# A change to a kernel

A Trainium2 kernel in raw Bass for eight cores. Each change is traced through the code before it is run; then its result is given, and at the end why.

## The inputs

From the reference program:

~~~python
kernel_name = 'mk_seq_preln_d1_jaxref_4096_63f434'
def setup_inputs(seed: int = 0):
    np.random.seed(seed)
    _w = jnp.asarray
    def _L0_attn_setup():
        import jax, jax.numpy as jnp
        import numpy as np
        HIDDEN = 4096
        NHQ = 32
        NHKV = 8
        HEAD_DIM = HIDDEN // NHQ
        THETA = 10000.0
        def _rope(x, theta_base):
            b, h, s, d = x.shape
            inv_freq = 1.0 / theta_base ** (jnp.arange(0, d, 2, dtype=jnp.float32)[:d // 2] / d)
            freqs = jnp.arange(s, dtype=jnp.float32)[:, None] * inv_freq[None, :]
            cos = jnp.cos(freqs).astype(x.dtype)
            sin = jnp.sin(freqs).astype(x.dtype)
            x1, x2 = (x[..., :d // 2], x[..., d // 2:])
            return jnp.concatenate([x1 * cos - x2 * sin, x2 * cos + x1 * sin], axis=-1)
        key = jax.random.key(seed)
        ks = jax.random.split(key, 5)
        std = 1.0 / np.sqrt(HIDDEN)
        x = jax.random.normal(ks[0], (2, 2048, HIDDEN), dtype=jnp.float32)
        Wq = jax.random.normal(ks[1], (HIDDEN, HIDDEN), dtype=jnp.float32) * std
        Wk = jax.random.normal(ks[2], (HIDDEN, NHKV * HEAD_DIM), dtype=jnp.float32) * std
        Wv = jax.random.normal(ks[3], (HIDDEN, NHKV * HEAD_DIM), dtype=jnp.float32) * std
        Wo = jax.random.normal(ks[4], (HIDDEN, HIDDEN), dtype=jnp.float32) * std
        return {'x': x, 'Wq': Wq, 'Wk': Wk, 'Wv': Wv, 'Wo': Wo}
    _L0_attn_in = _L0_attn_setup()
    def _L0_ffn_setup():
        import jax, jax.numpy as jnp
        import numpy as np
        LORA_R = 16
        SCALE = 16.0 / np.sqrt(16.0)
        NUM_EXPERTS = 4
        TOP_K = 2
        IN_F = 4096
        OUT_F = 4096
        key = jax.random.key(seed)
        k_x, k_a, k_b, k_r = jax.random.split(key, 4)
        x = jax.random.normal(k_x, (2, 2048, IN_F), dtype=jnp.float32)
        A = jax.random.normal(k_a, (NUM_EXPERTS, LORA_R, IN_F), dtype=jnp.float32) * (1.0 / np.sqrt(IN_F))
        B = jax.random.normal(k_b, (NUM_EXPERTS, OUT_F, LORA_R), dtype=jnp.float32) * 0.02
        Wr = jax.random.normal(k_r, (NUM_EXPERTS, IN_F), dtype=jnp.float32) * 0.02
        return {'x': x, 'A': A, 'B': B, 'Wr': Wr}
    _L0_ffn_in = _L0_ffn_setup()
    _d = {
        "L0_attn_x": _L0_attn_in["x"],
        "L0_attn_Wq": _L0_attn_in["Wq"],
        "L0_attn_Wk": _L0_attn_in["Wk"],
        "L0_attn_Wv": _L0_attn_in["Wv"],
        "L0_attn_Wo": _L0_attn_in["Wo"],
        "L0_ffn_A": _L0_ffn_in["A"],
        "L0_ffn_B": _L0_ffn_in["B"],
        "L0_ffn_Wr": _L0_ffn_in["Wr"],
    }
    _x0 = _d["L0_attn_x"]
    _d["L0_attn_x"] = jax.random.normal(jax.random.fold_in(jax.random.key(seed), 1), (8, 2048, 4096), dtype=_x0.dtype)
    del _x0
    return _d
~~~

## The kernel

This version passes the check below. Parts that the changes do not touch are left out, as marked.

~~~python
import numpy as np
import ml_dtypes
import concourse.bass as bass
import concourse.mybir as mybir
from concourse.bass_utils import run_bass_kernel_spmd
BFNP = ml_dtypes.bfloat16
F32 = mybir.dt.float32
F32R = mybir.dt.float32r
BF16 = mybir.dt.bfloat16
AX = mybir.AxisListType.X
OP = mybir.AluOpType
AF = mybir.ActivationFunctionType
NEG_SHIFT = -16.0
EPS = 1e-5
D = 4096
S = 2048
NCH = D // 128
NKV = 8
NG = 4
NT = S // 128
NE = 4
R = 16
ER = NE * R
EW = ER + NE + 1
SCL = float(1.0 / np.sqrt(128.0))
GQ = (1, 2, 3, 0)
TILES = tuple(4 * g + jl for g in range(NG) for jl in (3, 2, 1, 0))
STEPS = [(tp, j, i) for tp, j in enumerate(TILES) for i in range(j + 1)]
NSTEP = len(STEPS)
ENDS = [sum(j + 1 for j in TILES[:tp + 1]) - 1 for tp in range(NT)]
ONES_AT = {ENDS[tp] + 3: tp for tp in range(NT)}
OUT_AT = {ENDS[tp] + 5: tp for tp in range(NT)}
NTICK = NSTEP + 5
def stage_units(k):
    q = [(k, "Q", h, g) for h in range(4) for g in GQ]
    if k == 0:
        return [(k, c, 0, g) for g in range(NG) for c in "KV"] + q
    return q + [(k, c, 0, g) for c in "KV" for g in range(NG)]
UNITS = [u for k in range(NKV) for u in stage_units(k)]
NU = len(UNITS)
UNIT_NO = {u: n for n, u in enumerate(UNITS)}
ROPED = [u for u in UNITS if u[1] != "V"]
ROPE_NO = {u: n for n, u in enumerate(ROPED)}
HEADS = []
for u in UNITS:
    if u[:3] not in HEADS:
        HEADS.append(u[:3])
HEAD_NO = {hd: n for n, hd in enumerate(HEADS)}
FIRST_UNIT = {hd: min(n for n, u in enumerate(UNITS) if u[:3] == hd) for hd in HEADS}
FINAL_UNIT = {hd: max(n for n, u in enumerate(UNITS) if u[:3] == hd) for hd in HEADS}
NBLK = 4 * len(HEADS)
def ropes_ready(k, g):
    need = [(k, "K", 0, gg) for gg in range(g + 1)] + [(k, "Q", h, g) for h in range(4)]
    return max(ROPE_NO[u] for u in need) + 1
def adds_of(tp):
    return max(1, TILES[tp])
ADDS_THROUGH = [sum(adds_of(t) for t in range(tp + 1)) for tp in range(NT)]
ADDS_STAGE = ADDS_THROUGH[-1]
def adds_at(step):
    k, s = divmod(step, NSTEP)
    tp, j, i = STEPS[s]
    before = ADDS_THROUGH[tp] - adds_of(tp)
    return k * ADDS_STAGE + before + max(1, i)
def blk_slot(b):
    return b if b < 8 else (b - 8) % 7
def blk_fill(b):
    return sum(1 for x in range(b + 1) if blk_slot(x) == blk_slot(b))
def unit_ticks(n):
    k, pos = divmod(n, 24)
    if n < 24 or (n < NU and pos >= 16):
        return 0, 0, 0
    if n < NU:
        return k - 1, NTICK * pos // 16, NTICK * (pos + 1) // 16
    u = n - NU
    first = 0 if u == 0 else min(NTICK, 16 + 5 * (u - 1))
    return 7, first, min(NTICK, 16 + 5 * u)
def by_dve(n):
    return 2 + n % 2
def evacs_dve(n):
    return sum(by_dve(m) for m in range(n))
def evacs_act(n):
    return 4 * n - evacs_dve(n)
NH = 39
NW = 3
NOUT = 8
NPU = NG * 32
def deltas_in(u):
    g, j = divmod(u, 32)
    if g == 0 or j < 2 or j > 10:
        return range(0)
    a = 0 if j == 2 else 2 + 4 * (j - 3)
    return range((g - 1) * 32 + a, (g - 1) * 32 + min(32, 2 + 4 * (j - 2)))
def build_program():
    nc = bass.Bass("TRN2", target_bir_lowering=False)
    x_d = nc.dram_tensor("x", [S, D], F32, kind="ExternalInput").ap()
    xt_d = nc.dram_tensor("xt", [NG, 32, 128, 512], F32, kind="ExternalInput").ap()
    wqkv_d = nc.dram_tensor("wqkv", [NKV, 6, 128, D], F32, kind="ExternalInput").ap()
    wo_d = nc.dram_tensor("wo", [32, 128, D], F32, kind="ExternalInput").ap()
    awr_d = nc.dram_tensor("awr", [128, NCH * EW], F32, kind="ExternalInput").ap()
    bcat_d = nc.dram_tensor("bcat", [128, D // 2], F32, kind="ExternalInput").ap()
    cost_d = nc.dram_tensor("cost", [128, S], F32, kind="ExternalInput").ap()
    sint_d = nc.dram_tensor("sint", [128, S], F32, kind="ExternalInput").ap()
    iden_d = nc.dram_tensor("iden", [128, 128], BF16, kind="ExternalInput").ap()
    idenf_d = nc.dram_tensor("idenf", [EW, EW], F32, kind="ExternalInput").ap()
    tri_d = nc.dram_tensor("tri", [128, 128], BF16, kind="ExternalInput").ap()
    out_d = nc.dram_tensor("out", [NG, 32, 128, 512], F32, kind="ExternalOutput").ap()
    wos_d = nc.dram_tensor("wos", [32, 128, D], BF16, kind="Internal").ap()
    ao_d = nc.dram_tensor("aod", [NG, 128, 28 * 512], BF16, kind="Internal").ap()
    backing_h = nc.sbuf_tensor("backing", [128, 212800], mybir.dt.uint8).__enter__()
    base_addr = nc.lookup_mloc(backing_h).addr
    def at(name, cols, dtype, off):
        size = 2 if dtype == BF16 else 4
        assert off + cols * size <= 212800 and off % 4 == 0
        return nc.alloc_sbuf_tensor_at(name, [128, cols], dtype, offset=base_addr + off)
    XQ = 131072
    EO = XQ + 28672
    KO = EO + 4096
    TO = KO + 8192
    WR = TO + 16384
    ES = WR + 14336
    RC = ES + 4096
    TT = RC + 2048
    CO = TT + 2048
# ... lines 124 to 133 left out
    kt = at("kt", S, BF16, KO)
    vt = at("vt", S, BF16, KO + 4096)
    cost = at("cost_sb", S, F32, TO)
    sint = at("sint_sb", S, F32, TO + 8192)
# ... lines 138 to 140 left out
    rcp = [at(f"rcp{i}", 512, F32, ES + 2048 * i) for i in range(3)]
    tb = [at(f"t{i}", 512, BF16, TT + 1024 * i) for i in range(2)]
    onesf = at("onesf", 128, F32, TT)
    iden = at("iden_sb", 128, BF16, CO)
    tri = at("tri_sb", 128, BF16, CO + 256)
    onesr = at("onesr", 128, F32R, CO + 512)
# ... lines 147 to 157 left out
    h_off = ([28672, 30720] + [32768 + 2048 * i for i in range(16)]
             + [65536 + 8192 + 2048 * i for i in range(12)]
             + [3 * 32768 + 28672, 3 * 32768 + 30720] + [WR + 2048 * i for i in range(7)])
    h_free = ([UNIT_NO[(7, "V", 0, 0)]] * 2 + [UNIT_NO[(7, "V", 0, 1)]] * 16
              + [UNIT_NO[(7, "V", 0, 2)]] * 12 + [NU - 1] * 9)
    h = [at(f"h{i}", 512, F32, o) for i, o in enumerate(h_off)]
    wob = [at(f"wo{i}", D, BF16, o) for i, o in enumerate([TO, TO + 8192, 65536])]
    AQ = XQ + 4096
    awr = at("awr_sb", NCH * EW, BF16, AQ)
    shift = at("shift", 512, F32, AQ + 4416)
    ssq = at("ssq", 512, F32, AQ + 4416 + 2048)
    sq = at("sq", 512, F32, AQ + 4416 + 4096)
    dring = [at("d0", 512, BF16, AQ + 4416 + 6144), at("d1", 512, BF16, TT), at("d2", 512, BF16, TT + 1024)]
    csum = at("csum", EW, F32, AQ + 4416 + 7168)
    idenf = at("idenf_sb", EW, F32, AQ + 4416 + 7168 + 288)
    bcat = at("bcat_sb", D // 2, BF16, EO)
    midsb = at("midsb", 512, F32, KO)
    gcm = at("gcm", 272, F32, KO + 2048)
    gtmp = at("gtmp", 272, F32, KO + 3136)
    gmidT = at("gmidT", 512, BF16, KO + 4224)
    gmid = at("gmid", 256, BF16, KO + 5248)
    gsm = at("gsm", 128, F32, KO + 5760)
    bank = [nc.psum_tensor(f"bank{i}", [128, 512], F32).__enter__()[:, :] for i in range(8)]
    pbank, sbank, obank = bank[0:2], bank[2:4], bank[4:6]
    nbank, mbank = bank[6], bank[7]
    def obank_no(t):
        return (4, 5, 7)[t % NT % 3] if t < 7 * NT else 4 + t % 2
    def obank_of(t):
        return bank[obank_no(t)]
    def obank_before(t):
        return max([x for x in range(max(0, t - NT), t) if obank_no(x) == obank_no(t)], default=-1)
    lnbank = [b.bitcast(BF16) for b in bank[2:6]]
    mbank_bf = mbank.bitcast(BF16)
    dbank = bank[2:6]
    def sem(name):
        return nc.semaphore(name).__enter__()
    s_iden, s_tri, s_idf, s_xh = sem("iden_in"), sem("tri_in"), sem("idenf_in"), sem("x0_half_in")
    s_cos = [sem(f"cos{g}_in") for g in range(NG)]
    s_sin = [sem(f"sin{g}_in") for g in range(NG)]
    s_awr, s_bcat = sem("awr_in"), sem("bcat_in")
    s_x = [sem(f"x{i}_in") for i in range(4)]
    s_w = [sem(f"w{i}_in") for i in range(8)]
    s_conv = [sem(f"wo_kept{i}") for i in range(4)]
    s_aod = [sem(f"ao{g}_kept") for g in range(NG)]
    s_aol = [sem(f"ao{i}_in") for i in range(2)]
    s_wol = [sem(f"wo{i}_in") for i in range(NW)]
    s_xl = [sem(f"xt{i}_in") for i in range(NOUT)]
    s_out = [sem(f"out{i}_done") for i in range(NOUT)]
    s_cv, s_bn, s_ag, s_nm = sem("consts"), sem("bnstats"), sem("bnaggr"), sem("nmean_done")
    s_ln1, s_rs, s_xn = sem("lnvar"), sem("negmr_done"), sem("normed")
    s_tp, s_evd, s_eva = sem("tile_transposed"), sem("xnT_by_dve"), sem("xnT_by_act")
    s_prj, s_blk = sem("unit_done"), sem("block_used")
    s_rr, s_rope = sem("rope_products"), sem("rope_done")
    s_vT, s_vtp, s_ve = sem("vT_evac"), sem("v_transposed"), sem("v_evac")
    s_sc, s_ex, s_tri_v, s_pv, s_es = (sem("scores_done"), sem("exp_done"), sem("tri_done"),
                                       sem("pv_done"), sem("rowsum_add"))
    s_n, s_ln, s_rcp, s_ao = sem("rowsum_bcast"), sem("rowsum_ln"), sem("rowsum_rcp"), sem("ao_done")
    s_wo, s_h, s_hb = sem("wo_unit_done"), sem("resid_done"), sem("h0_cast")
    s_shm, s_sh, s_d = sem("shift_mm"), sem("shift_done"), sem("d_done")
    s_sq, s_ss = sem("square_done"), sem("square_sum")
    s_mid, s_me, s_st, s_cs, s_csd = (sem("mid_mm"), sem("mid_evac"), sem("token_stats"),
                                      sem("colsum_mm"), sem("colsum_evac"))
    s_gv, s_gr, s_gx, s_gt, s_gte = (sem("gate_ops"), sem("rstd2_done"), sem("gate_exp"),
                                     sem("gmidT_mm"), sem("gmidT_evac"))
    s_dl, s_la = sem("delta_mm"), sem("delta_add")
    def qhead(k, g, hh, p0=0, p1=128):
        return qslot[(k % 2, g)][p0:p1, hh * 512:(hh + 1) * 512]
    def qtile(k, g, jl):
        return qslot[(k % 2, g)][:, :].rearrange("p (h t) -> p h t", t=512)[
            :, :, jl * 128:(jl + 1) * 128]
    def heads4(ap):
        return ap.rearrange("p (h q) -> p h q", q=128)
    def xchunk(g, ci):
        if g == NG - 1:
            return xnT[:, g * NCH * 512:(g + 1) * NCH * 512].rearrange(
                "p (j c) -> p j c", j=4)[:, :, ci * 128:(ci + 1) * 128]
        return heads4(xnT[:, (g * NCH + ci) * 512:(g * NCH + ci + 1) * 512])
    def xnT_place(n, q):
        g, jl = divmod(n, 4)
        if g == NG - 1:
            c0 = g * NCH * 512 + jl * D + q * 1024
            return heads4(xnT[:, c0:c0 + 1024])
        return xnT[:, (g * NCH + q * 8) * 512:(g * NCH + q * 8 + 8) * 512].rearrange(
            "p (a t) -> p a t", t=512)[:, :, jl * 128:(jl + 1) * 128]
    def x_fill(n):
        return (n % 4, n // 4 + 1) if n < 12 else ((0, 4), (1, 4), (3, 4), (0, 5))[n - 12]
    def xs_half(n, half):
        if n == 14:
            return xsn[3][:, (4096 if half else 6144) + 0:(6144 if half else 8192)]
        return xsn[x_fill(n)[0]][:, half * 2048:(half + 1) * 2048]
    GATE_OPS = 18
    def tensor_program(e):
        def tile_transposes(n, q):
            src = xs_half(n, q // 2)
            e.wait_ge(s_xn, 2 * n + 2 if n == 14 else 2 * n + q // 2 + 1)
            if n and q < by_dve(n - 1):
                e.wait_ge(s_evd, evacs_dve(n - 1) + q + 1)
            elif n:
                e.wait_ge(s_eva, evacs_act(n - 1) + q - by_dve(n - 1) + 1)
            for c in range(8):
                m = nc.tensor.transpose(lnbank[q][:, c * 128:(c + 1) * 128],
                                        src[:, (q % 2 * 8 + c) * 128:(q % 2 * 8 + c + 1) * 128],
                                        iden[:, :])
            m.then_inc(s_tp, 1)
        def score(step):
            k, s = divmod(step, NSTEP)
            tp, j, i = STEPS[s]
            g, jl = divmod(j, 4)
            if tp % 4 == 0 and i == 0:
                e.wait_ge(s_rope, ropes_ready(k, g))
            if step >= 2:
                e.wait_ge(s_ex, step - 1)
            nc.tensor.matmul(heads4(sbank[step % 2]), kt[:, i * 128:(i + 1) * 128],
                             qtile(k, g, jl), start=True, stop=True).then_inc(s_sc, 1)
        def values(step):
            k, s = divmod(step, NSTEP)
            tp, j, i = STEPS[s]
            t = k * NT + tp
            if i == 0 and obank_before(t) >= 0:
                e.wait_ge(s_ao, obank_before(t) + 1)
            if i == 0 and tp == 2 and t < 7 * NT:
                e.wait_ge(s_ve, 4 * k + 4)
            if i == 0 and tp % 4 == 0:
                e.wait_ge(s_ve, k * 4 + j // 4 + 1)
            e.wait_ge(s_ex, step + 1)
            if i == j:
                e.wait_ge(s_tri_v, t + 1)
            nc.tensor.matmul(obank_of(t), vt[:, i * 128:(i + 1) * 128], ering[step % 4][:, :],
                             start=(i == 0), stop=(i == j)).then_inc(s_pv, 1)
        def row_sums(t):
            k, tp = divmod(t, NT)
            e.wait_ge(s_es, k * ADDS_STAGE + ADDS_THROUGH[tp])
            if t:
                e.wait_ge(s_ln, t)
            nc.tensor.matmul(nbank, onesr[:, :], esum[t % 3][:, :],
                             start=True, stop=True).then_inc(s_n, 1)
        def tick(k, s):
            if s < NSTEP:
                score(k * NSTEP + s)
            if s in ONES_AT:
                row_sums(k * NT + ONES_AT[s])
            if 3 <= s < NSTEP + 3:
                values(k * NSTEP + s - 3)
        def v_transposes(n):
            k, c, hh, g = UNITS[n]
            nv = k * 4 + g
            e.wait_ge(s_vT, nv + 1)
            if nv:
                e.wait_ge(s_ve, nv)
            if k and c == "V" and g == 0:
                e.wait_ge(s_ao, k * NT)
            for a in range(4):
                m = nc.tensor.transpose(mbank_bf[:, a * 128:(a + 1) * 128],
                                        tb[nv % 2][:, a * 128:(a + 1) * 128], iden[:, :])
            m.then_inc(s_vtp, 1)
        def tick_slots(n, span):
            k, a, b = unit_ticks(n)
            at_mm = {}
            for x in range(a, b):
                at_mm.setdefault((2 * (x - a) + 1) * span // (2 * (b - a)), []).append(x)
            return k, at_mm
        def bank_free(n):
            if n < 2:
                return
            u = UNITS[n - 2]
            if u[1] == "V":
                e.wait_ge(s_vT, u[0] * 4 + u[3] + 1)
            else:
                e.wait_ge(s_rr, 3 * (ROPE_NO[u] + 1))
        def delta_pair(d):
            g, j = divmod(d, 32)
            if d % 32 == 0:
                e.wait_ge(s_gte, g + 1)
            if d == 0:
                e.wait_ge(s_bcat, 16)
            if d >= 4:
                e.wait_ge(s_la, d - 2)
            block = slice((j // 2) * 128, (j // 2 + 1) * 128)
            nc.tensor.matmul(dbank[d % 4], bcat[0:64, block], gmidT[0:64, :],
                             start=True, stop=True).then_inc(s_dl, 1)
            nc.tensor.matmul(dbank[d % 4 + 1], bcat[64:128, block], gmidT[64:128, :],
                             start=True, stop=True).then_inc(s_dl, 1)
        def mid_product(u):
            g, j = divmod(u, 32)
            e.wait_ge(s_d, u + 1)
            if u == 0:
                e.wait_ge(s_awr, 16)
            nc.tensor.matmul(mbank[0:EW, :], awr[:, j * EW:(j + 1) * EW], dring[u % 3][:, :],
                             start=(j == 0), stop=(j == 31)).then_inc(s_mid, 1)
        def shift_product(g):
            e.wait_ge(s_hb, g + 1)
            if g == 0:
                e.wait_ge(s_ve, 4 * NKV)
            else:
                e.wait_ge(s_me, g)
            nc.tensor.matmul(mbank, onesb[:, :], dring[(g * 32) % 3][:, :],
                             start=True, stop=True).then_inc(s_shm, 1)
        def column_sums():
            e.wait_ge(s_ln, NKV * NT)
            for ci in range(NCH):
                m = nc.tensor.matmul(nbank[:, 0:EW], onesb[:, :], awr[:, ci * EW:(ci + 1) * EW],
                                     start=(ci == 0), stop=(ci == NCH - 1))
            m.then_inc(s_cs, 1)
        def token_stats(g):
            e.wait_ge(s_me, g + 1)
            e.wait_ge(s_ss, 31 * (g + 1))
            if g == 0:
                e.wait_ge(s_csd, 1)
                e.wait_ge(s_idf, 16)
            else:
                e.wait_ge(s_gv, GATE_OPS * g)
            for t in range(4):
                nc.tensor.transpose(nbank[:, t * EW:(t + 1) * EW],
                                    midsb[0:EW, t * 128:(t + 1) * 128], idenf[0:EW, 0:EW])
            for t in range(4):
                m = nc.tensor.matmul(nbank[:, 4 * EW + t:4 * EW + t + 1],
                                     ssq[:, t * 128:(t + 1) * 128], onec[:, 0:1],
                                     start=True, stop=True)
            m.then_inc(s_st, 1)
        def gmid_transposes(g):
            e.wait_ge(s_gv, GATE_OPS * (g + 1))
            if g == 0:
                e.wait_ge(s_ex, NKV * NSTEP)
            else:
                e.wait_ge(s_la, g * 32)
            for p0 in (0, 64):
                for t in range(4):
                    m = nc.tensor.matmul(dbank[3][p0:p0 + 64, t * 128:(t + 1) * 128],
                                         gmid[:, t * 64:(t + 1) * 64], iden[:, :],
                                         start=True, stop=True)
            m.then_inc(s_gt, 1)
        e.wait_ge(s_iden, 16)
# ... lines 390 to 392 left out
        for n, (k, c, hh, g) in enumerate(UNITS):
            hd = HEAD_NO[(k, c, hh)]
            first, final = n == FIRST_UNIT[(k, c, hh)], n == FINAL_UNIT[(k, c, hh)]
            ka, at_mm = tick_slots(n, 32)
            bank_free(n)
            if k == 0 and c == "K":
                e.wait_ge(s_evd, evacs_dve(4 * g + 4))
                e.wait_ge(s_eva, evacs_act(4 * g + 4))
            for ci in range(NCH):
                b = 4 * hd + ci // 8
                if first and ci % 8 == 0:
                    e.wait_ge(s_w[blk_slot(b)], 16 * blk_fill(b))
                m = nc.tensor.matmul(heads4(pbank[n % 2]),
                                     wblk[blk_slot(b)][:, (ci % 8) * 128:(ci % 8 + 1) * 128],
                                     xchunk(g, ci), start=(ci == 0), stop=(ci == NCH - 1))
                if ci == NCH - 1:
                    m.then_inc(s_prj, 1)
                elif final and ci % 8 == 7:
                    m.then_inc(s_blk, 1)
                for s in at_mm.get(ci, ()):
                    tick(ka, s)
                if ci % 4 == 3 and n < 6:
                    tile_transposes(4 + 2 * n + ci // 16, ci % 16 // 4)
                if ci == 15 and n and UNITS[n - 1][1] == "V":
                    v_transposes(n - 1)
        for u in range(NPU):
            g, j = divmod(u, 32)
            ka, at_mm = tick_slots(NU + u, 27 if u == 0 else 32)
            dl = list(deltas_in(u))
            if u >= 2:
                e.wait_ge(s_h, u - 1)
            else:
                bank_free(NU + u)
            if j == 0:
                e.wait_ge(s_aol[g % 2], 16 * (g // 2 + 1))
            e.wait_ge(s_wol[u % NW], 16 * (u // NW + 1))
            for ci in range(NCH):
                if j == 0 and ci == 28:
                    e.wait_ge(s_ao, 7 * NT + 4 * (g + 1))
                src = aoT[g % 2][:, ci * 512:(ci + 1) * 512] if ci < 28 else qhead(7, g, ci - 28)
                m = nc.tensor.matmul(pbank[u % 2], wob[u % NW][:, ci * 128:(ci + 1) * 128], src,
                                     start=(ci == 0), stop=(ci == NCH - 1))
                if ci == NCH - 1:
                    m.then_inc(s_wo, 1)
                for s in at_mm.get(ci, ()):
                    tick(ka, s)
                if u == 0 and ci == 15:
                    v_transposes(NU - 1)
                if ci == 13 and len(dl) == 4:
                    delta_pair(dl[0])
                if ci == 29 and len(dl):
                    delta_pair(dl[-2])
                if ci == 6 and j == 1 and g:
                    token_stats(g - 1)
                if ci == 8 and j == 2:
                    mid_product(u - 2)
                if ci == 12 and j == 2 and g:
                    gmid_transposes(g - 1)
                if ci == 16 and j == 1:
                    shift_product(g)
                if ci == 24 and u and j != 1:
                    mid_product(u - 1)
            if u == 31:
                column_sums()
        mid_product(NPU - 1)
        token_stats(NG - 1)
        gmid_transposes(NG - 1)
        for d in range(96, 128, 2):
            delta_pair(d)
    def scalar_program(e):
        def normalise(n, between):
# ... lines 464 to 472 left out
            e.wait_ge(s_nm, n + 1)
            nc.scalar.activation(negmr[p], nmean[p], AF.Identity, scale=rstd[p]).then_inc(s_rs, 1)
            e.wait_ge(s_rs, n + 1)
            a = 1 if n == 14 else 0
            nc.scalar.activation(xs_half(n, a), xs[b][:, a * 2048:(a + 1) * 2048], AF.Identity,
                                 bias=negmr[p], scale=rstd[p]).then_inc(s_xn, 1)
            between()
            e.wait_ge(s_xn, 2 * n + 1)
            nc.scalar.activation(xs_half(n, 1 - a), xs[b][:, (1 - a) * 2048:(2 - a) * 2048],
                                 AF.Identity, bias=negmr[p], scale=rstd[p]).then_inc(s_xn, 1)
        def evac_xnT(n):
            for q in range(by_dve(n), 4):
                e.wait_ge(s_tp, 4 * n + q + 1)
                nc.scalar.activation(xnT_place(n, q), heads4(lnbank[q]), AF.Identity).then_inc(s_eva, 1)
        def evac_vT(n):
            k, c, hh, g = UNITS[n]
            nv = k * 4 + g
            e.wait_ge(s_prj, n + 1)
            if k == 0:
                e.wait_ge(s_rope, ROPE_NO[(0, "K", 0, g)] + 1)
            else:
                e.wait_ge(s_rope, ROPE_NO[(k, "K", 0, NG - 1)] + 1)
            if nv >= 2:
                e.wait_ge(s_vtp, nv - 1)
            nc.scalar.activation(tb[nv % 2][:, :], pbank[n % 2], AF.Identity).then_inc(s_vT, 1)
        def evac_v(n):
            k, c, hh, g = UNITS[n]
            nv = k * 4 + g
            e.wait_ge(s_vtp, nv + 1)
            if k:
                e.wait_ge(s_pv, k * NSTEP)
            nc.scalar.activation(vt[:, g * 512:(g + 1) * 512], mbank_bf[:, 0:512],
                                 AF.Identity).then_inc(s_ve, 1)
        def exponentials(step):
            e.wait_ge(s_sc, step + 1)
            if step >= 4:
                e.wait_ge(s_pv, step - 3)
                e.wait_ge(s_es, adds_at(step - 4))
            nc.scalar.activation(ering[step % 4][:, :], sbank[step % 2], AF.Exp,
                                 bias=cvals[:, 3:4], scale=cvals[:, 2:3]).then_inc(s_ex, 1)
        def inverse_sums(t):
            e.wait_ge(s_n, t + 1)
            nc.scalar.activation(rcp[t % 3][:, :], nbank, AF.Ln).then_inc(s_ln, 1)
            e.wait_ge(s_ln, t + 1)
            nc.scalar.activation(rcp[t % 3][:, :], rcp[t % 3][:, :], AF.Exp, scale=-1.0).then_inc(s_rcp, 1)
        def tick(k, s):
            if s < NSTEP:
                exponentials(k * NSTEP + s)
            if s in ONES_AT:
                inverse_sums(k * NT + ONES_AT[s])
        def square(u):
            g, j = divmod(u, 32)
            e.wait_ge(s_d, u + 1)
            if j == 0:
                if g:
                    e.wait_ge(s_st, g)
                else:
                    e.wait_ge(s_aod[1], 16 * 7)
                nc.scalar.activation(ssq[:, :], dring[u % 3][:, :], AF.Square).then_inc(s_sq, 1)
                return
            if 31 * g + j - 1 >= 1:
                e.wait_ge(s_ss, 31 * g + j - 1)
            nc.scalar.activation(sq[:, :], dring[u % 3][:, :], AF.Square).then_inc(s_sq, 1)
        def evac_mid(g):
            e.wait_ge(s_mid, 32 * (g + 1))
            if g:
                e.wait_ge(s_st, g)
            nc.scalar.activation(midsb[0:EW, :], mbank[0:EW, :], AF.Identity).then_inc(s_me, 1)
        def gate_rows(g):
            e.wait_ge(s_gv, GATE_OPS * g + 4)
            nc.scalar.activation(gsm[:, 16:20], gsm[:, 12:16], AF.Ln,
                                 bias=cvals[:, 0:1]).then_inc(s_gr, 1)
            e.wait_ge(s_gr, 2 * g + 1)
            nc.scalar.activation(gsm[:, 20:24], gsm[:, 16:20], AF.Exp,
                                 scale=cvals[:, 1:2]).then_inc(s_gr, 1)
            e.wait_ge(s_gv, GATE_OPS * g + 13)
            nc.scalar.activation(gsm[:, 64:80], gsm[:, 48:64], AF.Exp).then_inc(s_gx, 1)
        def evac_gmidT(g):
            e.wait_ge(s_gt, g + 1)
            if g:
                e.wait_ge(s_dl, 32 * g)
            nc.scalar.activation(gmidT[:, :], dbank[3], AF.Identity).then_inc(s_gte, 1)
        e.wait_ge(s_cv, 8)
        nc.scalar.activation(small[:, 17:18], onec, AF.Ln)
        for n in range(NT):
            def between(n=n):
                if n:
                    evac_xnT(n - 1)
            normalise(n, between)
            if n in (8, 12):
                evac_vT(UNIT_NO[(0, "V", 0, (n - 8) // 4)])
            if n in (9, 13):
                evac_v(UNIT_NO[(0, "V", 0, (n - 9) // 4)])
        evac_xnT(NT - 1)
        evac_vT(UNIT_NO[(0, "V", 0, 2)])
        evac_v(UNIT_NO[(0, "V", 0, 2)])
        evac_vT(UNIT_NO[(0, "V", 0, 3)])
        for n in range(8, NU):
            k, a, b = unit_ticks(n)
            half = (a + b) // 2
            for s in range(a, half):
                tick(k, s)
            if UNITS[n - 1][1] == "V":
                evac_v(n - 1)
            for s in range(half, b):
                tick(k, s)
            if UNITS[n][1] == "V":
                evac_vT(n)
        for u in range(NPU):
            g, j = divmod(u, 32)
            k, a, b = unit_ticks(NU + u)
            early = (a + b) // 2 if u == 0 else min(b, a + 2)
            for s in range(a, early):
                tick(k, s)
            if u == 0:
                evac_v(NU - 1)
            if j == 2:
                square(u - 2)
            if u and j != 1:
                square(u - 1)
            for s in range(early, b):
                tick(k, s)
            if g and j == 0:
                evac_mid(g - 1)
            if g and j == 1:
                gate_rows(g - 1)
            if g and j == 2:
                evac_gmidT(g - 1)
        square(NPU - 1)
        evac_mid(NG - 1)
        gate_rows(NG - 1)
        evac_gmidT(NG - 1)
    def vector_program(e):
        def stats(n):
            p = n % 2
            b, fill = x_fill(n)
            if n:
                e.wait_ge(s_x[b], 16 * fill)
# ... lines 611 to 618 left out
            e.wait_ge(s_bn, 8 * (n + 1))
            if n >= 2:
                e.wait_ge(s_rs, n - 1)
            nc.vector.bn_aggr(agg[p], bst[:, :]).then_inc(s_ag, 1)
            e.wait_ge(s_ag, n + 1)
            nc.vector.tensor_scalar(nmean[p], agg[p][:, 0:1], -1.0, 0.0,
                                    OP.mult, OP.add).then_inc(s_nm, 1)
        def evac_xnT(n, q):
            e.wait_ge(s_tp, 4 * n + q + 1)
            nc.vector.tensor_copy(xnT_place(n, q), heads4(lnbank[q])).then_inc(s_evd, 1)
        def rope(n):
            k, c, hh, g = UNITS[n]
            no = ROPE_NO[UNITS[n]]
            p = pbank[n % 2]
            c0 = g * 512
            e.wait_ge(s_prj, n + 1)
            if k == 0 and c == "K":
                e.wait_ge(s_cos[g], 16)
                e.wait_ge(s_sin[g], 16)
            if no:
                e.wait_ge(s_rope, no)
            if k == 0 and c == "K" and g:
                e.wait_ge(s_vtp, g)
            elif (k == 0 and hh == 0 and g == GQ[0]) or (k and c == "Q" and hh == 0 and g == GQ[0]):
                e.wait_ge(s_vtp, 4 * k if k else 4)
            nc.vector.tensor_tensor(tb[0][:, :], p, cost[:, c0:c0 + 512], OP.mult).then_inc(s_rr, 1)
            nc.vector.tensor_tensor(tb[1][0:64, :], p[64:128, :], sint[64:128, c0:c0 + 512],
                                    OP.mult).then_inc(s_rr, 1)
            nc.vector.tensor_tensor(tb[1][64:128, :], p[0:64, :], sint[0:64, c0:c0 + 512],
                                    OP.mult).then_inc(s_rr, 1)
            if c == "K":
                dst = kt[:, c0:c0 + 512]
                if k:
                    e.wait_ge(s_sc, k * NSTEP)
            else:
                dst = qhead(k, g, hh)
                if g == 0 and k:
                    e.wait_ge(s_aod[0], 16 * k)
                elif g and k >= 2:
                    e.wait_ge(s_aod[g], 16 * (k - 1))
            e.wait_ge(s_rr, 3 * (no + 1))
            nc.vector.tensor_tensor(dst, tb[0][:, :], tb[1][:, :], OP.add).then_inc(s_rope, 1)
        def accumulate(step):
            k, s = divmod(step, NSTEP)
            tp, j, i = STEPS[s]
            t = k * NT + tp
            er = ering[step % 4]
            e.wait_ge(s_ex, step + 1)
# ... lines 667 to 673 left out
            if i <= 1 and t >= 3:
                e.wait_ge(s_ao, t - 2)
            if i == 0:
                nc.vector.tensor_copy(esum[t % 3][:, :], er[:, :]).then_inc(s_es, 1)
# ... lines 678 to 684 left out
        def attention_out(t):
            k, tp = divmod(t, NT)
            g, jl = divmod(TILES[tp], 4)
            e.wait_ge(s_rcp, t + 1)
            e.wait_ge(s_pv, k * NSTEP + ENDS[tp] + 1)
            nc.vector.tensor_tensor(qtile(k, g, jl), heads4(obank_of(t)), heads4(rcp[t % 3][:, :]),
                                    OP.mult).then_inc(s_ao, 1)
        def tick(k, s):
            if s in OUT_AT:
                attention_out(k * NT + OUT_AT[s])
            if s < NSTEP:
                accumulate(k * NSTEP + s)
        def residual(u):
            hs = h[u % NH]
            e.wait_ge(s_xl[u % NOUT], 16 * (u // NOUT + 1))
            e.wait_ge(s_wo, u + 1)
            nc.vector.tensor_tensor(hs[:, :], pbank[u % 2], hs[:, :], OP.add).then_inc(s_h, 1)
        def cast_first(g):
            u = g * 32
            e.wait_ge(s_h, u + 1)
            if u >= 3:
                e.wait_ge(s_mid, u - 2)
                e.wait_ge(s_sq, u - 2)
            else:
                e.wait_ge(s_aod[1], 16 * 7)
                e.wait_ge(s_aod[2], 16 * 7)
                e.wait_ge(s_aod[3], 16 * 7)
            nc.vector.tensor_copy(dring[u % 3][:, :], h[u % NH][:, :]).then_inc(s_hb, 1)
        def shift_copy(g):
            e.wait_ge(s_shm, g + 1)
            nc.vector.tensor_copy(shift[:, :], mbank).then_inc(s_sh, 1)
            e.wait_ge(s_sh, g + 1)
        def centre(u):
            e.wait_ge(s_h, u + 1)
            if u >= 3:
                e.wait_ge(s_mid, u - 2)
                e.wait_ge(s_sq, u - 2)
            elif u:
                e.wait_ge(s_vtp, 4 * NKV)
            nc.vector.tensor_tensor(dring[u % 3][:, :], h[u % NH][:, :], shift[:, :],
                                    OP.subtract).then_inc(s_d, 1)
        def gates(g):
            n0 = GATE_OPS * g
            mt = nbank[:, 0:4 * EW].rearrange("p (t v) -> p t v", v=EW)
            cm = gcm[:, :].rearrange("p (t v) -> p t v", v=EW - 1)
            tm = gtmp[:, :].rearrange("p (t v) -> p t v", v=EW - 1)
            lg = cm[:, :, ER:ER + NE]
            sums = [128, 4, EW - 1]
            four = [128, 4, NE]
            def row(c):
                return gsm[:, c:c + 4]
            def row3(c, shape):
                return row(c).unsqueeze(2).broadcast_to(shape)
            def grid(c):
                return gsm[:, c:c + 16].rearrange("p (t v) -> p t v", v=NE)
            e.wait_ge(s_st, g + 1)
            if g == 0:
                e.wait_ge(s_csd, 1)
            nc.vector.tensor_scalar(row(0).unsqueeze(2), mt[:, :, EW - 1:EW], 1.0 / D, 0.0,
                                    OP.mult, OP.add).then_inc(s_gv, 1)
            nc.vector.tensor_scalar(row(4), nbank[:, 4 * EW:4 * EW + 4], 1.0 / D, 0.0,
# ... lines 746 to 786 left out
        def add_delta(d):
            hs = h[d % NH]
            e.wait_ge(s_dl, d + 1)
            nc.vector.tensor_tensor(hs[:, :], dbank[d % 4], hs[:, :], OP.add).then_inc(s_la, 1)
# ... lines 791 to 799 left out
        e.wait_ge(s_cv, 8)
        for n in range(NT):
            stats(n)
            if n:
                for q in range(by_dve(n - 1)):
                    evac_xnT(n - 1, q)
            if n in (6, 10, 14):
                rope(UNIT_NO[(0, "K", 0, (n - 6) // 4)])
        for q in range(by_dve(NT - 1)):
            evac_xnT(NT - 1, q)
        rope(UNIT_NO[(0, "K", 0, 3)])
        e.wait_ge(s_tri, 16)
        for n in range(8, NU):
            k, a, b = unit_ticks(n)
            for s in range(a, b):
                tick(k, s)
            if UNITS[n][1] != "V":
                rope(n)
        for u in range(NPU):
            g, j = divmod(u, 32)
            k, a, b = unit_ticks(NU + u)
            for s in range(a, b):
                tick(k, s)
# ... lines 823 to 841 left out
    def sync_program(e):
        def load_x(n):
            b, fill = x_fill(n)
            if n >= 4:
                prev = max(m for m in range(n) if x_fill(m)[0] == b)
                e.wait_ge(s_tp, 4 * (prev + 1))
            if n == 0:
                e.dma_start(xs[0][:, 0:2048], x_d[0:128, 0:2048]).then_inc(s_xh, 16)
                e.dma_start(xs[0][:, 2048:4096], x_d[0:128, 2048:4096]).then_inc(s_x[0], 16)
                return
            e.dma_start(xs[b][:, :], x_d[n * 128:(n + 1) * 128, :]).then_inc(s_x[b], 16)
        def load_tables(g):
            cols = slice(g * 512, (g + 1) * 512)
            e.dma_start(cost[:, cols], cost_d[:, cols]).then_inc(s_cos[g], 16)
            e.dma_start(sint[:, cols], sint_d[:, cols]).then_inc(s_sin[g], 16)
        def load_wo(u):
            buf = u % NW
            if u == 0:
                e.wait_ge(s_rope, len(ROPED))
                for i in range(4):
                    e.wait_ge(s_conv[i], 16 * 32)
            elif u == 2:
                e.wait_ge(s_prj, UNIT_NO[(7, "V", 0, 2)] + 1)
            elif u >= NW:
                e.wait_ge(s_wo, u - NW + 1)
            e.dma_start(wob[buf][:, :], wos_d[u % 32:u % 32 + 1, :, :]).then_inc(s_wol[buf], 16)
        def load_ao(g):
            if g == 0:
                e.wait_ge(s_prj, UNIT_NO[(7, "V", 0, 0)] + 1)
            elif g == 1:
                e.wait_ge(s_prj, NU)
            else:
                e.wait_ge(s_wo, 32 * (g - 1))
            e.wait_ge(s_aod[g], 16 * 7)
            e.dma_start(aoT[g % 2][:, :], ao_d[g:g + 1, :, :]).then_inc(s_aol[g % 2], 16)
        def load_xt(u):
            g, j = divmod(u, 32)
            if u < NH:
                e.wait_ge(s_prj, h_free[u] + 1)
            else:
                e.wait_ge(s_out[(u - NH) % NOUT], 16 * ((u - NH) // NOUT + 1))
            if u >= NOUT:
                e.wait_ge(s_h, u - NOUT + 1)
            e.dma_start(h[u % NH][:, :], xt_d[g:g + 1, j:j + 1, :, :]).then_inc(s_xl[u % NOUT], 16)
        def store(d):
            g, j = divmod(d, 32)
            e.wait_ge(s_la, d + 1)
            if d >= NOUT:
                e.wait_ge(s_out[d % NOUT], 16 * (d // NOUT))
            e.dma_start(out_d[g:g + 1, j:j + 1, :, :], h[d % NH][:, :]).then_inc(s_out[d % NOUT], 16)
        load_x(0)
        e.dma_start(iden[:, :], iden_d[:, :]).then_inc(s_iden, 16)
        e.dma_start(tri[:, :], tri_d[:, :]).then_inc(s_tri, 16)
        for n in range(1, 4):
            load_x(n)
        for n in range(4, NT):
            load_x(n)
            if n % 4 == 0:
                load_tables(n // 4 - 1)
        load_tables(NG - 1)
        for k in range(7):
            for g in range(NG):
                e.wait_ge(s_ao, k * NT + 4 * (g + 1))
                e.dma_start(ao_d[g:g + 1, :, k * 2048:(k + 1) * 2048],
                            qslot[(k % 2, g)][:, :]).then_inc(s_aod[g], 16)
# ... lines 907 to 927 left out
    def gpsimd_program(e):
        conv = 0
        for b in range(NBLK):
            hd, q = divmod(b, 4)
            k, c, hh = HEADS[hd]
            col = {"Q": hh, "K": 4, "V": 5}[c]
            if b >= 8:
                prev = b - 8 if b < 15 else b - 7
# ... lines 936 to 957 left out
        for u in range(NPU):
# ... lines 959 to 964 left out
            if u == 30:
                e.wait_ge(s_pv, NKV * NSTEP)
                e.wait_ge(s_es, NKV * ADDS_STAGE)
                e.dma_start(bcat[:, :], bcat_d[:, :]).then_inc(s_bcat, 16)
    with nc.Block() as block:
        @block.tensor
        def _(e):
            tensor_program(e)
        @block.scalar
        def _(e):
            scalar_program(e)
        @block.vector
        def _(e):
            vector_program(e)
        @block.sync
        def _(e):
            sync_program(e)
        @block.gpsimd
        def _(e):
            gpsimd_program(e)
    return nc
def make_tables():
# ... lines 987 to 993 left out
    sint = np.ascontiguousarray(np.concatenate([sinv.T, -sinv.T], axis=0))
    iden = np.eye(128, dtype=np.float32).astype(BFNP)
    idenf = np.eye(EW, dtype=np.float32)
    m = np.arange(128)[:, None]
    q = np.arange(128)[None, :]
    tri = (q >= m).astype(np.float32).astype(BFNP)
    return cost, sint, iden, idenf, tri
def column_blocks(w):
    n = w.shape[1] // 128
    return np.ascontiguousarray(
        w.reshape(NCH, 128, n, 128).transpose(2, 1, 0, 3).reshape(n, 128, D))
def make_inputs(wq, wk, wv, wo, A, B, Wr):
    cost, sint, iden, idenf, tri = make_tables()
    q = column_blocks(wq).reshape(NKV, 4, 128, D)
    kk = column_blocks(wk).reshape(NKV, 1, 128, D)
    vv = column_blocks(wv).reshape(NKV, 1, 128, D)
    wqkv = np.ascontiguousarray(np.concatenate([q, kk, vv], axis=1))
    a = np.concatenate([A.transpose(2, 0, 1).reshape(D, ER), Wr.T,
# ... lines 1012 to 1017 left out
    return dict(wqkv=wqkv, wo=column_blocks(wo), awr=awr, bcat=bcat, cost=cost, sint=sint,
                iden=iden, idenf=idenf, tri=tri)
def kernel(L0_attn_x, L0_attn_Wq, L0_attn_Wk, L0_attn_Wv, L0_attn_Wo,
           L0_ffn_A, L0_ffn_B, L0_ffn_Wr):
# ... lines 1022 to 1043 left out
~~~

## The check

Each version is built for the chip and then run in the instruction-level simulator with its race detector on. The run must end, and the outputs must be finite and agree with the reference within bounds. A version can fail by a data race, a semaphore race, a deadlock, NaN or inf, wrong values, a read of memory that it has not written, or a refusal by the build. The simulator fills memory that was never written with NaN and refuses most reads of bytes that still belong to an earlier tile.

## Change 1, to the kernel above

~~~diff
--- before.py
+++ after.py
@@ -187,7 +187,6 @@
     def obank_before(t):
         return max([x for x in range(max(0, t - NT), t) if obank_no(x) == obank_no(t)], default=-1)
     lnbank = [b.bitcast(BF16) for b in bank[2:6]]
-    mbank_bf = mbank.bitcast(BF16)
     dbank = bank[2:6]
     def sem(name):
         return nc.semaphore(name).__enter__()
@@ -208,7 +207,7 @@
     s_tp, s_evd, s_eva = sem("tile_transposed"), sem("xnT_by_dve"), sem("xnT_by_act")
     s_prj, s_blk = sem("unit_done"), sem("block_used")
     s_rr, s_rope = sem("rope_products"), sem("rope_done")
-    s_vT, s_vtp, s_ve = sem("vT_evac"), sem("v_transposed"), sem("v_evac")
+    s_vT, s_vtd = sem("vT_evac"), sem("v_turned")
     s_sc, s_ex, s_tri_v, s_pv, s_es = (sem("scores_done"), sem("exp_done"), sem("tri_done"),
                                        sem("pv_done"), sem("rowsum_add"))
     s_n, s_ln, s_rcp, s_ao = sem("rowsum_bcast"), sem("rowsum_ln"), sem("rowsum_rcp"), sem("ao_done")
@@ -275,10 +274,8 @@
             t = k * NT + tp
             if i == 0 and obank_before(t) >= 0:
                 e.wait_ge(s_ao, obank_before(t) + 1)
-            if i == 0 and tp == 2 and t < 7 * NT:
-                e.wait_ge(s_ve, 4 * k + 4)
             if i == 0 and tp % 4 == 0:
-                e.wait_ge(s_ve, k * 4 + j // 4 + 1)
+                e.wait_ge(s_vtd, 64 * (k * 4 + j // 4 + 1))
             e.wait_ge(s_ex, step + 1)
             if i == j:
                 e.wait_ge(s_tri_v, t + 1)
@@ -298,18 +295,6 @@
                 row_sums(k * NT + ONES_AT[s])
             if 3 <= s < NSTEP + 3:
                 values(k * NSTEP + s - 3)
-        def v_transposes(n):
-            k, c, hh, g = UNITS[n]
-            nv = k * 4 + g
-            e.wait_ge(s_vT, nv + 1)
-            if nv:
-                e.wait_ge(s_ve, nv)
-            if k and c == "V" and g == 0:
-                e.wait_ge(s_ao, k * NT)
-            for a in range(4):
-                m = nc.tensor.transpose(mbank_bf[:, a * 128:(a + 1) * 128],
-                                        tb[nv % 2][:, a * 128:(a + 1) * 128], iden[:, :])
-            m.then_inc(s_vtp, 1)
         def tick_slots(n, span):
             k, a, b = unit_ticks(n)
             at_mm = {}
@@ -347,7 +332,7 @@
         def shift_product(g):
             e.wait_ge(s_hb, g + 1)
             if g == 0:
-                e.wait_ge(s_ve, 4 * NKV)
+                e.wait_ge(s_ao, 7 * NT)
             else:
                 e.wait_ge(s_me, g)
             nc.tensor.matmul(mbank, onesb[:, :], dring[(g * 32) % 3][:, :],
@@ -413,8 +398,6 @@
                     tick(ka, s)
                 if ci % 4 == 3 and n < 6:
                     tile_transposes(4 + 2 * n + ci // 16, ci % 16 // 4)
-                if ci == 15 and n and UNITS[n - 1][1] == "V":
-                    v_transposes(n - 1)
         for u in range(NPU):
             g, j = divmod(u, 32)
             ka, at_mm = tick_slots(NU + u, 27 if u == 0 else 32)
@@ -436,8 +419,6 @@
                     m.then_inc(s_wo, 1)
                 for s in at_mm.get(ci, ()):
                     tick(ka, s)
-                if u == 0 and ci == 15:
-                    v_transposes(NU - 1)
                 if ci == 13 and len(dl) == 4:
                     delta_pair(dl[0])
                 if ci == 29 and len(dl):
@@ -493,16 +474,17 @@
             else:
                 e.wait_ge(s_rope, ROPE_NO[(k, "K", 0, NG - 1)] + 1)
             if nv >= 2:
-                e.wait_ge(s_vtp, nv - 1)
+                e.wait_ge(s_vtd, 64 * (nv - 1))
             nc.scalar.activation(tb[nv % 2][:, :], pbank[n % 2], AF.Identity).then_inc(s_vT, 1)
-        def evac_v(n):
+        def turn_v(n):
             k, c, hh, g = UNITS[n]
             nv = k * 4 + g
-            e.wait_ge(s_vtp, nv + 1)
+            e.wait_ge(s_vT, nv + 1)
             if k:
                 e.wait_ge(s_pv, k * NSTEP)
-            nc.scalar.activation(vt[:, g * 512:(g + 1) * 512], mbank_bf[:, 0:512],
-                                 AF.Identity).then_inc(s_ve, 1)
+            for a in range(4):
+                e.dma_start(vt[:, g * 512 + a * 128:g * 512 + (a + 1) * 128],
+                            tb[nv % 2][:, a * 128:(a + 1) * 128], transpose=True).then_inc(s_vtd, 16)
         def exponentials(step):
             e.wait_ge(s_sc, step + 1)
             if step >= 4:
@@ -562,10 +544,10 @@
             if n in (8, 12):
                 evac_vT(UNIT_NO[(0, "V", 0, (n - 8) // 4)])
             if n in (9, 13):
-                evac_v(UNIT_NO[(0, "V", 0, (n - 9) // 4)])
+                turn_v(UNIT_NO[(0, "V", 0, (n - 9) // 4)])
         evac_xnT(NT - 1)
         evac_vT(UNIT_NO[(0, "V", 0, 2)])
-        evac_v(UNIT_NO[(0, "V", 0, 2)])
+        turn_v(UNIT_NO[(0, "V", 0, 2)])
         evac_vT(UNIT_NO[(0, "V", 0, 3)])
         for n in range(8, NU):
             k, a, b = unit_ticks(n)
@@ -573,7 +555,7 @@
             for s in range(a, half):
                 tick(k, s)
             if UNITS[n - 1][1] == "V":
-                evac_v(n - 1)
+                turn_v(n - 1)
             for s in range(half, b):
                 tick(k, s)
             if UNITS[n][1] == "V":
@@ -585,7 +567,7 @@
             for s in range(a, early):
                 tick(k, s)
             if u == 0:
-                evac_v(NU - 1)
+                turn_v(NU - 1)
             if j == 2:
                 square(u - 2)
             if u and j != 1:
@@ -638,9 +620,9 @@
             if no:
                 e.wait_ge(s_rope, no)
             if k == 0 and c == "K" and g:
-                e.wait_ge(s_vtp, g)
+                e.wait_ge(s_vtd, 64 * g)
             elif (k == 0 and hh == 0 and g == GQ[0]) or (k and c == "Q" and hh == 0 and g == GQ[0]):
-                e.wait_ge(s_vtp, 4 * k if k else 4)
+                e.wait_ge(s_vtd, 64 * (4 * k if k else 4))
             nc.vector.tensor_tensor(tb[0][:, :], p, cost[:, c0:c0 + 512], OP.mult).then_inc(s_rr, 1)
             nc.vector.tensor_tensor(tb[1][0:64, :], p[64:128, :], sint[64:128, c0:c0 + 512],
                                     OP.mult).then_inc(s_rr, 1)
@@ -720,7 +702,7 @@
                 e.wait_ge(s_mid, u - 2)
                 e.wait_ge(s_sq, u - 2)
             elif u:
-                e.wait_ge(s_vtp, 4 * NKV)
+                e.wait_ge(s_vtd, 64 * 4 * NKV)
             nc.vector.tensor_tensor(dring[u % 3][:, :], h[u % NH][:, :], shift[:, :],
                                     OP.subtract).then_inc(s_d, 1)
         def gates(g):
~~~

### Trace

1. The diff, hunk by hunk.
 - `mbank_bf` is removed; bank 7 no longer carries V transposes.
 - `s_vtp` and `s_ve` are replaced by one semaphore, `s_vtd`.
 - `values`: the `tp == 2` wait goes; the other becomes `64 * (k * 4 + j // 4 + 1)`.
 - `v_transposes` and its two call sites are removed from the tensor program.
 - `shift_product(0)` waits `s_ao >= 7 * NT` instead of `s_ve >= 32`.
 - `evac_vT` waits `s_vtd >= 64 * (nv - 1)`.
 - `evac_v` becomes `turn_v`: four transposing DMAs on the ACT queue, `tb[nv % 2]` to `vt`, each +16 on `s_vtd`.
 - `evac_v` calls are renamed at four places.
 - `rope` and `centre` wait on `s_vtd`.

2. Names. `mbank_bf`, `s_ve` and `s_vtp` have no printed user left; the printed waits on them are all changed. Parts of several programs are left out, so an unseen user cannot be judged. `turn_v` is defined before its calls, and `vt`, `tb` and `s_vtd` exist.

3. Is the DMA legal? Source and destination are 128x128 bf16 slices in SBUF, issued from ACT. The Trainium skill's DMA page requires HWDGE, a 2-byte dtype, a partition count that is a multiple of 16, an SBUF destination and 32-byte alignment. `KO = 131072 + 28672 + 4096 = 163840`, so `vt` starts at 167936 = 32 * 5248. `TT = 163840 + 8192 + 16384 + 14336 + 4096 + 2048 = 208896 = 32 * 6528`. Slices step 256 bytes. `base_addr` is not shown, but relative offsets are all aligned. No other printed queue transposes, so two streams do not meet. Nothing here points to a refusal.

4. Values. The old code transposed each 128-column block of `tb` into the same block of `mbank_bf` and copied it to `vt[:, g*512:(g+1)*512]`. The new DMA writes block `a` transposed to column `g*512 + a*128`. The result is the same layout and dtype.

5. Is `vt` free when the DMA writes it? For `k = 0` nothing has read it. For `k >= 1` the ACT queue waits `s_pv >= k * NSTEP`, that is, every product of stages before `k` has completed, before the DMA is issued. The source is covered by `e.wait_ge(s_vT, nv + 1)`, which waits on ACT's own write. Both sides of the copy are ordered at issue.

6. Bank 7. Output tiles with `t % 16 % 3 == 2` and `t < 112` use it. The removed `tp == 2` wait protected V transposes in that bank, which no longer exist. Tile reuse is still guarded by `obank_before`: for `t = 5` it gives 2, wait `s_ao >= 3`. The last user before `shift_product(0)` is tile 110, and `s_ao >= 112` covers its read. That question closes.

7. Deadlock? First unit of stage `k`, for `k >= 2`: ACT runs half of about 8 ticks, then `turn_v` of the last V unit of stage `k-1`. The tensor engine's early `values` wait for g = 0 only (steps 0 to 9 are tiles 3, 2, 1, 0), whose DMAs were issued three units earlier. The vector engine runs its ticks and then `rope`, which waits `64 * 4 * k`; the last 64 come from that mid-unit `turn_v`. Its `s_pv` need concerns stage `k-2`, already ticked through. For Wo unit 0, ticks 0 to 15 are split at 8; g = 1 first enters `values` at step 10 and was turned earlier. No cycle appears.

8. Counting within a single V unit. Four DMAs share `s_vtd`, but all printed waits are multiples of 64, so one unit alone is counted whole. The question is whether two units can be in flight together: then a target of `64 * m` could be met partly by unit `m`'s increments while unit `m-1` is unfinished.

9. Stage 0. V units are nv = 0..3, interleaved with K. `rope` for K g = 1 waits `s_vtd >= 64`; `evac_vT(nv = 1)` waits for that rope through `s_rope`; `turn_v(nv = 1)` waits for that evacuation. So unit 1's DMAs are issued after unit 0's 64 have arrived. The same chain holds for g = 2 (128) and g = 3 (192). Stage 0 is ordered.

10. Stage 1. `stage_units(1)` gives Q, then K for all g, then V for all g, so V units nv = 4, 5, 6, 7 are consecutive. The first Q rope of stage 1 waits `s_vtd >= 256`, so units 0..3 are done. On ACT the order for these units, which have no ticks (`pos >= 16`), is:
 - `evac_vT(4)`: waits 192; already met.
 - `turn_v(4)`: issues four DMAs, total heading to 320.
 - `evac_vT(5)`: waits `64 * 4 = 256`; already met, says nothing of unit 4.
 - `turn_v(5)`: waits `s_vT >= 6` and `s_pv >= 136`; neither depends on unit 4's DMAs.
 - `evac_vT(6)`: waits `64 * 5 = 320`.
 Thus at the 320 wait eight DMAs may be outstanding, four from unit 4 and four from unit 5, all adding to `s_vtd`. The total 320 can be reached as, for example, 256 + 48 + 16.

11. Does something else order units 4 and 5? The K ropes precede both, and `evac_vT` for each waits only on `s_rope` of K g = 3. The tensor engine's projection of nv = 5 waits in `bank_free` on older banks' `s_vT` or `s_rr`, not on `s_vtd`. The next `rope` is in stage 2. No printed edge makes `turn_v(5)` wait for unit 4. The same queue does not help: the DMA page says completion is not FIFO per issuing engine, and that two DMAs in flight sharing one semaphore let a wait pass before the first has landed.

12. Consequence. `evac_vT(6)` overwrites `tb[0]`, which unit 4's DMAs read, behind that ambiguous 320. `values` in stage 1 for g = 0 waits the same 320 and reads `vt` written by unit 4. Likewise 384 mixes units 5 and 6, and nv = 28..31 repeat the pattern. The final 2048 wait in `centre` is safe since it needs every increment. In time a whole unit of 32 matmuls usually separates the groups, so data would likely land, but the program does not enforce it.

13. Contrast with the kernel's other DMA semaphores: `store` waits on `s_out[d % NOUT]` before issuing another on that slot, and loads use one semaphore per buffer. `s_vtd` has neither form of separation between consecutive V units.

14. Weighing. Operands, layout, bank 7 and liveness close. The single lasting fault is a `64 * m` wait that increments of two consecutive V units can meet, first at 320 in stage 1. The underlying data hazards on `tb` and `vt` rest on that same wait, so the semaphore itself is the earlier object of complaint. The forecast is a semaphore race; the remaining doubt is whether the detector treats DMAs of one queue as ordered.

Verdict before the run: it fails with a semaphore race (chance of passing: 20 in 100).

### Result

The version failed with a semaphore race.

~~~text
SemaphoreRace: Activation (I-18200) waits for semaphore $170 v_turned >= 320, which can be met by Activation (I-18184) (incremented it to 272), Activation (I-18185) (incremented it to 288), Activation (I-18186) (incremented it to 304), Activation (I-18187) (incremented it to 320) and also by Activation (I-18194) (incremented it to 336), Activation (I-18195) (incremented it to 352), Activation (I-18196) (incremented it to 368), Activation (I-18197) (incremented it to 384): on hardware the wait may pass after either.
~~~

## Trying a fix

Step 10 found it: `v_turned >= 320` is `evac_vT` for nv = 6; increments to 272 through 320 are intended for unit 4, those to 336 through 384 come from unit 5. `turn_v` must therefore hold each unit's DMAs until the previous unit's `64 * nv` have arrived.

~~~diff
--- before.py
+++ after.py
@@ -481,4 +481,6 @@
             nv = k * 4 + g
             e.wait_ge(s_vT, nv + 1)
+            if nv:
+                e.wait_ge(s_vtd, 64 * nv)
             if k:
                 e.wait_ge(s_pv, k * NSTEP)
~~~

Every printed wait on `s_vtd` is a multiple of 64, and each unit's increments now follow those of all earlier units, so no wait can be met by a later unit, in any stage. The new wait needs only DMAs already issued on ACT, so it closes no cycle. What remains is a second fault hidden by the first, in the transposed data or in an ordering that `s_vtp` or `s_ve` once supplied; the printed lines show none. Chance of passing: 86 in 100.

The patched version passed the check.

The pass bears out the added wait; the patched version was not run on a chip. It cures the fault and keeps the transposing DMAs. It gives up the overlap of consecutive V units' DMAs and holds the ACT queue meanwhile. "`turn_v` must therefore hold each unit's DMAs" is too strong: separate semaphores for even and odd `nv` could also keep the counts apart. The same wait placed in `evac_vT`, which comes before `turn_v` on ACT, would also order the units.

## Why change 1 failed

The deciding rule, from the message and the Trainium skill's DMA page, is that increments of two transfers in flight can jointly meet a count meant for the earlier one, even when one queue issued both.

Before the change `v_transposes` waited `s_ve >= nv`, and each unit raised `s_vtp` once, by a TensorE instruction.

A chip could be harmed (not run): the page reports stale data on trn2 from such sharing. Here `tb[0]` could be overwritten while it is still being read, or `vt` read too early.

The trace in hindsight. The forecast was right. Step 10 decided it, and step 11 found no edge that orders the two units. Step 11's "waits only on `s_rope` of K g = 3" is too narrow, since `evac_vT` also waits on `s_prj` and `s_vtd`, but neither of those waits orders them.

Step 13 is false in "loads use one semaphore per buffer": `load_xt` fills `h[u % NH]`, 39 buffers, on `s_xl[u % NOUT]`, 8 semaphores, and is kept apart by its wait on `s_h`. The verdict did not depend on it.

The closing doubt, whether DMAs of one queue count as ordered, is settled: the checker does not order their increments. The patched version leaves out the bank 7 waits as change 1 did, and the run showed no second fault. Step 3's search for a second transposing queue could not cover left-out lines, and step 12's remark on usual timing was a guess.

To carry over. When several DMAs raise one shared semaphore, list for each wait every DMA that can already be issued; if a later transfer's increments can fill the count, separate them by semaphore or by a wait before the next issue.
